# A change to a kernel

A Trainium2 kernel in raw Bass. Each change is traced through the code before it is run; then its result is given, and at the end why.

## The kernel

This version passes the check below. Parts that the changes do not touch are left out, as marked.

~~~python
import itertools
import numpy as np
from contextlib import ExitStack
import concourse.bass as bass
from concourse import mybir
F32 = mybir.dt.float32
F32R = mybir.dt.float32r
I32 = mybir.dt.int32
U32 = mybir.dt.uint32
ALU = mybir.AluOpType
ACT = mybir.ActivationFunctionType
AX = mybir.AxisListType
P = 128
B, T, M, D = 2, 1024, 2048, 512
# ... lines 15 to 17 left out
NC = D // P
# ... lines 19 to 23 left out
HT = NT // NH
# ... lines 25 to 37 left out
PASSES = 3
# ... lines 39 to 59 left out
        self.sem, self.value = sem, 0
class Signal:
    def __init__(self, on, by=1):
        self.on, self.sem, self.by, self.at = on, on.sem, by, {}
# ... lines 64 to 73 left out
    def wait_ge(self, sem, value):
        if self.seen.get(id(sem), 0) < value:
            self.seen[id(sem)] = value
            self.engine.wait_ge(sem, value)
class Steps:
    def __init__(self, engine, sem):
        self.engine, self.sem, self.value = engine, sem, 0
# ... lines 81 to 93 left out
def program(nc, t):
    ctx = ExitStack()
    with ctx:
        def signal(name, by=1):
            return Signal(Semaphore(ctx.enter_context(nc.semaphore(name))), by)
        def signals(name, n, by=1):
            return [signal(f"{name}{i}", by) for i in range(n)]
# ... lines 101 to 161 left out
        slot_i, slot_row, slot_col = (put(f"slot_{n}", [P, TOPK, HT], I32) for n in ("i", "row", "col"))
# ... lines 163 to 166 left out
        before = put("before", [P, HT + 1, E])
# ... lines 168 to 175 left out
        w_parts = {"k": [put(f"wk_{p}", [P, NC, D], F32R) for p in ("hi", "lo")],
                   "v": [put(f"wv_{p}", [P, NC, D], F32R) for p in ("hi", "lo")]}
        raw = [put(f"raw{i}", [P, NC, HALF]) for i in range(2)]
        src_parts = [[put(f"src{i}_{p}", [P, NC, HALF], F32R) for p in ("hi", "lo")] for i in range(2)]
        out_parts = [[put(f"out{i}_{p}", [P, HALF], F32R) for p in ("hi", "lo")] for i in range(2)]
        put = Shelf(nc, loop_base)
        w_parts["q"] = [put(f"wq_{p}", [P, NC, D], F32R) for p in ("hi", "lo")]
        wo, wxq = put("wo", [P, NC, D]), put("wxq", [P, NC, D])
# ... lines 184 to 191 left out
        bias_rows = {n: put(f"b{n}_row", [P, D]) for n in ("k", "v", "o", "xo")}
        same_head, head_of = put("same_head", [P, P]), put("head_of", [P, HG])
        one_tile, zero_tile = (put(f"{n}_tile", [P, NT, HG], F32R) for n in ("one", "zero"))
        bq_col = put("bq_col", [P, NG])
# ... lines 196 to 204 left out
        w_raw = {"v": put("wv_raw", [P, NC, D]), "q": put("wq_raw", [P, NC, D]), "k": raw[1],
                 "ck": k_half, "cv": Shelf(nc, v_half_at)("xwv_raw", [P, NC, D])}
        w_parts["ck"], w_parts["cv"] = w_parts["k"], w_parts["v"]
# ... lines 208 to 235 left out
        stay_of = list(itertools.accumulate(int(i > 0 and turns[i - 1][0] != n) for i, (n, _) in enumerate(turns)))
        last_of = {stay: turn for turn, stay in enumerate(stay_of)}
        first_of = {stay: last_of[stay - 1] + 1 if stay else 0 for stay in last_of}
        LAST = len(turns) - 1
        HALF_TURN = MT // 2
        def by_vector(t, s):
            return t == LAST or t == LAST - 1 and s >= HALF_TURN
        def by_fours(t, s):
            return t * MT + s < B * NG * MT - FOUR
        def four_of(t, s):
            return (t * MT + s) // FOUR % FOUR
        def chunk_of(b, mc):
            return B * NH + b * MCH + mc
# ... lines 249 to 256 stand in the diff
        part_out, v_out = signals("part_out", 2, 32), signals("v_out", 2, 16)
        ones_set = signal("ones_set")
        chunk_hi, weight_hi = signals_on("sources_hi", 2)
        chunk_lo, weight_lo = signals_on("sources_lo", 2)
        x_biased = signal("x_biased", HT)
        keys_summed, values_summed, queries_summed, kv_summed = signals_on("projections_summed", 4)
        keys_biased, keys_below, values_done, keys_done = signals_on("keys_values_done", 4)
        keys_exp, queries_above = signals_on("features_ready", 2)
        queries_below, queries_done = signals_on("queries_done", 2)
        kv_added, kv_masked = signals_on("kv_done", 2)
        heads_summed, heads_scaled = signal("heads_summed"), signal("heads_scaled")
        att_turned, att_t_done = signal("att_turned"), signal("att_t_done")
        projected, row_added = signal("projected"), signal("row_added")
        x1_done, x1_biased = signal("x1_done"), signal("x1_biased", HT)
        x1_turned, x1_t_done = signal("x1_turned"), signal("x1_t_done")
        xq_summed, x1_logits_summed = signals_on("x1_products", 2)
        ctx_k_summed = signal("ctx_k_summed")
        part_hi, part_lo = signal("part_hi"), signal("part_lo")
        ctx_v_summed, ctx_v_copied = signal("ctx_v_summed"), signal("ctx_v_copied")
        k_in = [signals(f"k_in{i}_", MCH, 16) for i in range(2)]
        q_in = signals("q_in", PLACES, 16)
        v_in = signals("v_in", VQ, 16)
        shift_in = signals("shift_in", PLACES, 32)
        ones_in, xwo_in, y_in = signals("ones_in", 2, 64), signal("xwo_in", 4 * 16), signals("y_in", NH, 16)
        parts_in = signal("parts_in", 16)
        max_scored, max_taken = signal("max_scored"), signal("max_taken")
        top_taken, inverted = signals_on("tops_inverses", 2)
        top_hi, shift_copied = signals_on("shift_parts", 2)
        shift_turned = signal("shift_turned")
        scored, exp_done = signal("scored"), signal("exp_done")
        num_summed, num_copied = signal("num_summed"), signal("num_copied")
        pair_added, divided, top_lo = signals_on("pool_done", 3)
        fours_added = signals("fours_added", FOUR, 16)
        last_pair_added = signal("last_pair_added")
        den_summed, den_copied = signal("den_summed"), signal("den_copied")
        counts_zero, router_ready, folded = signals_on("fold_done", 3)
        fold_in = signal("fold_in", 2 * 16)
        folds_summed, folds_turned = signals_on("folds_summed", 2)
        fold_copied, parts_copied = signals_on("parts_copied", 2)
        xo_summed, xo_added = signal("xo_summed"), signal("xo_added")
        shift_ready, x2_done = signal("shift_ready"), signal("x2_done")
        router_exp = signal("router_exp")
# ... lines 299 to 301 left out
        x2_out = signals("x2_out", NH, 32)
        w1_in, w2_in, b2_in = signal("w1_in", 16), signal("w2_in", 16), signals("b2_in", 2, 16)
        b1_in = signal("b1_in", 16)
        tok_ready = signal("tok_ready")
        xg_in = signals("xg_in", NS, 16)
        xe_turned, xe_split_hi, xe_split = signal("xe_turned"), signal("xe_split_hi"), signal("xe_split")
        w1_split_hi, w2_split_hi = signals_on("experts_hi", 2)
        w1_split, w2_split = signals_on("experts_split", 2)
        up_summed, hid_done = signal("up_summed"), signal("hid_done")
        hid_split_hi, hid_split = signal("hid_split_hi"), signal("hid_split")
        down_summed, eo_biased, eo_ready = signal("down_summed"), signal("eo_biased"), signal("eo_ready")
        y_added = signal("y_added", 16)
        yf_in = signals("yf_in", PIECES_Y, 16)
        final_stats, final_root = signal("final_stats"), signal("final_root")
        final_act, final_dve = signal("final_act"), signal("final_dve")
        out_done = signals("out_done", 2, 16)
# ... lines 318 to 325 stand in the diff
            "store_ones": lambda: (ones_out,),
            "split_chunk": lambda m, c: (chunk_hi, chunk_lo),
            "split_weight": lambda n, c: (weight_hi, weight_lo),
            "fetch_x": lambda b, h: (x_in[h], x_biased),
            "keys": lambda m, n: (keys_summed, keys_biased, keys_below, keys_exp),
            "values": lambda m, n: (values_summed, values_done, keys_done),
            "queries": lambda m, g: (queries_summed, queries_below, queries_above, queries_done),
            "kv": lambda m, g: (kv_summed, kv_added),
            "mask_kv": lambda b: (kv_masked,),
            "heads": lambda b, n, p: (heads_summed, heads_scaled),
            "turn_heads": lambda b, n: (att_turned, att_t_done),
# ... lines 337 to 341 left out
            "xq": lambda b, h, g: (xq_summed, part_hi, part_lo, part_out[part_slot["xq", b, h, g]]),
# ... lines 343 to 399 left out
        emptied_by = {
            "keys": keys_biased, "values": values_done, "queries": queries_above, "kv": kv_added,
            "heads": heads_scaled, "turn_heads": att_t_done, "project": row_added, "turn_x1": x1_t_done,
            "xq": part_lo, "ctx_k": part_lo, "ctx_v": ctx_v_copied, "max": max_taken, "shift": shift_copied,
# ... lines 404 to 407 left out
        SHARED = ("xq", "x1_logits", "ctx_k")
# ... lines 409 to 412 left out
        def do(stage, *key, ring=None):
            unit = (stage, *key)
            if ring is not None:
                take_bank(unit, ring.next())
            if stage in SHARED:
                s = len(part_slot) % 2
                part_slot[unit], part_before[unit], part_last[s] = s, part_last[s], unit
            plan.append(unit)
            for x in signals_of[stage](*key) if stage in signals_of else ():
                x.expect(unit if stage in SHARED and x in (part_hi, part_lo, *part_out) else key)
# ... lines 423 to 445 left out
        main_bank, side_bank = Ring(0, 1, 2, 3), Ring(4, 5, 6, 7)
        def load_chunk(m):
            if m < len(chunks):
                do("load_chunk", m)
        def split_chunk(m, c):
            if m < len(chunks):
                do("split_chunk", m, c)
        def fetch_x(b, h):
            if b < B:
                do("fetch_x", b, h)
        def linear_attention_sums(b):
            for h in range(NH):
# ... lines 458 to 465 stand in the diff
                            do("split_weight", "q", c)
                    split_chunk(m + 1, n)
                    yield
                for g in range(NG):
                    do("queries", m, g, ring=main_bank)
                    yield
                    if g == 0:
                        for gg in range(NG):
                            do("kv", m, gg, ring=main_bank)
                        if h == NH - 1:
                            do("mask_kv", b)
                        if m == B * NH - 1:
                            do("load_weight", "ck")
                            do("load_weight", "cv")
                        yield
                    elif m == B * NH - 1 and g < NG - 1:
                        for c in range(NC):
                            do("split_weight", ("ck", "cv")[g - 1], c)
        SUM_UNITS = NH * (2 * HT + NG + 1)
        def attention_rows(b):
            def stage(n):
                if 2 <= n:
                    do("project", b, n - 2, ring=side_bank)
                if 1 <= n <= NT:
                    do("turn_heads", b, n - 1, ring=side_bank)
                if n < NT:
                    for pair in range(NG // 2):
                        do("heads", b, n, pair, ring=side_bank)
            def turn_x1(h, first):
                for k in (first, first + 1):
                    do("turn_x1", b, h, k, ring=side_bank)
# ... lines 497 to 510 left out
            do("x1_logits", b, 0, ring=side_bank)
            do("xq", b, 0, 0, ring=side_bank)
# ... lines 513 to 515 left out
            for g in range(1, NG):
                do("xq", b, 0, g, ring=side_bank)
# ... lines 518 to 523 left out
            do("x1_logits", b, 1, ring=side_bank)
            for g in range(NG):
                do("xq", b, 1, g, ring=side_bank)
                yield
        ROW_UNITS = NT + 2 + NG - 1 + 2 + NG
        def context(b):
            for mc in range(MCH):
                m = chunk_of(b, mc)
                load_chunk(m + 2)
                for u in range(NG):
                    i = main_bank.next()
# ... lines 535 to 539 left out
                    i = main_bank.next()
# ... lines 541 to 550 left out
        def maxima_of(t):
            for mc in range(MCH):
                for k in range(HT):
                    for j in range(HG):
                        do("max", t, mc, k, j, ring=max_bank)
# ... lines 556 to 560 left out
        def shift(t, ring):
            do("shift", t, ring=ring)
# ... lines 563 to 593 left out
        def project_rows(b, h, part):
            for k in range(HT):
                yield WITH_PE
                do("rows", b, h, k, part, ring=next_s_bank)
        def fold_weights():
            yield WITH_PE
            do("fold", ring=next_s_bank)
            yield WITH_PE
            do("fold_turn", ring=next_s_bank)
# ... lines 603 to 605 left out
        def rows_of(b, h):
# ... lines 607 to 620 left out
            do("logits", b, h, ring=next_s_bank)
# ... lines 622 to 632 left out
            do("ranks", b, h, ring=next_s_bank)
# ... lines 634 to 641 left out
            do("table", b, h, ring=next_s_bank)
# ... lines 643 to 681 left out
                job(*key)
        def denominators(until):
            while pending and pending[0][0] <= until:
                _, t, s = pending.pop(0)
                if s == (3 if by_fours(t, 0) else 1):
                    take_bank(("den", t), DEN)
                do("den", t, s)
                if s == MT - 1:
                    do("copy_den", t)
                    divisions.extend((t, q) for q in range(PIECES))
                    divisions_from[0] = clock
# ... lines 693 to 701 stand in the diff
            do("split_weight", "k", c)
        for c in range(NC):
# ... lines 704 to 710 stand in the diff
        for _ in linear_attention_sums(0):
            pass
        together(linear_attention_sums(1), attention_rows(0), ROW_UNITS, 0, SUM_UNITS)
        together(context(0), attention_rows(1), ROW_UNITS, 0, CONTEXT_UNITS - 2 * NG)
        first_part = (*part_out, *v_out, *x1_out, ones_out, xq_summed, ctx_k_summed, ctx_v_summed, part_hi, part_lo,
                      ctx_v_copied, x_biased)
        gate("loads", *first_part)
        load_q(0)
        load_k(0, 0)
        load_q(1)
        do("one_rows", 0)
# ... lines 722 to 751 left out
        for s in range(2):
            for j in range(HG):
                do("score", 0, s, j, ring=next_score_bank)
# ... lines 755 to 769 left out
        for turn, (n, h) in enumerate(turns):
            b, g = groups[n]
            stay = stay_of[turn]
            for s in range(0, MT, 2):
# ... lines 774 to 777 left out
                def scores(units):
                    for u in units:
                        if following[0] < len(turns):
                            do("score", following[0], following[1] + u // HG, u % HG, ring=next_score_bank)
# ... lines 782 to 859 left out
        do("logits", b, h, ring=next_s_bank)
# ... lines 861 to 864 left out
        do("ranks", b, h, ring=next_s_bank)
# ... lines 866 to 870 left out
        do("table", b, h, ring=next_s_bank)
# ... lines 872 to 879 left out
        def turn_xe(e, i):
            if e < E:
                do("turn_xe", e, i, ring=xe_ring)
# ... lines 883 to 892 left out
        for e in range(E):
            do("fetch_b2", e)
            for f in range(NF):
                do("up", e, f, ring=up_ring)
# ... lines 897 to 899 left out
            for i in range(NS):
                turn_xe(e + 1, i)
                gather(e + 2, i)
                do("down", e, i, ring=down_ring)
# ... lines 904 to 917 left out
        def three_passes(left, right):
            return [(a, b_) for c in range(NC) for a, b_ in ((left[0][:, c], right[0][:, c]),
                                                             (left[0][:, c], right[1][:, c]),
                                                             (left[1][:, c], right[0][:, c]))]
        def columns(parts, cols):
            return [part[:, :, cols] for part in parts]
        def chunk_columns(m, n):
            return columns(src_parts[m % 2], slice(n * P, (n + 1) * P))
        def tile_of(n):
            return slice(n * P, (n + 1) * P)
        def summed_last(m):
            if m < B * NH:
                return queries_summed[m, NG - 1]
            b, mc = divmod(m - B * NH, MCH)
            return ctx_v_summed[b, mc, NG - 1]
# ... lines 933 to 939 stand in the diff
        def tiles_of(t):
            return slice(t % 2 * HT, (t % 2 + 1) * HT)
        def queries_of(t, rows_=slice(0, STK + SHIFT)):
            return q_stack[t % PLACES][rows_, :, :]
        def keys_of(t):
            return k_stack[stay_of[t] % 2]
        def probs_of(t, s):
            four, place = divmod(t * MT + s, FOUR)
            return probs[(four - (0, 3, 4, 7)[place]) % len(probs)]
        def out_rows(q):
            rows_of_all = t["out"].rearrange("b s d -> (b s) d")
# ... lines 951 to 956 left out
        def _(_eng):
# ... lines 958 to 962 left out
            def accumulate(out, operands, start=True, stop=True):
                for n, (lhsT, rhs) in enumerate(operands):
                    done = nc.tensor.matmul(out, lhsT, rhs, start=start and n == 0,
                                            stop=stop and n == len(operands) - 1)
                return done
            def transpose_tile(out, row):
                for c in range(NC):
                    done = nc.tensor.transpose(out[:, tile_of(c)], row[:, tile_of(c)], identity[:, :])
                return done
            def keys(m, n):
                terms = three_passes(chunk_columns(m, n), w_parts["k"])
                out = free_bank("keys", m, n)
                for c in range(NC):
                    if m == 0:
                        pe.wait_ge(*chunk_lo[m, c])
                        pe.wait_ge(*weight_lo["k", c])
                    else:
                        pe.wait_ge(*chunk_lo[m, NC - 1])
                    done = accumulate(out, terms[c * PASSES:(c + 1) * PASSES], start=c == 0, stop=c == NC - 1)
# ... lines 982 to 989 stand in the diff
                accumulate(out, three_passes(columns(w_parts["q"], tile_of(g)), src_parts[m % 2])) \
                    .then_inc(queries_summed.sem, 1)
            def kv_sums(m, g):
                out = free_bank("kv", m, g)
                pe.wait_ge(*keys_done[m, HT - 1])
                pe.wait_ge(*ones_set[()])
                accumulate(out[:, 0:P + 1], [(k_half[:, n, tile_of(g)], v_half[:, n, g, :]) for n in range(HT)]) \
                    .then_inc(kv_summed.sem, 1)
            def heads(b, n, pair):
                out = free_bank("heads", b, n, pair)
                pe.wait_ge(*kv_masked[b])
                pe.wait_ge(*queries_done[b * NH + n // HT, NG - 1])
                for k in range(2):
                    g = 2 * pair + k
                    done = accumulate(out[:, k * (P + HG):(k + 1) * (P + HG)], [(q_t[:, g, tile_of(n)], kv[:, g, :])])
# ... lines 1005 to 1010 left out
            def project(b, n):
                out = free_bank("project", b, n)
                pe.wait_ge(*att_t_done[b, n])
                pe.wait_ge(*w_in["o"]["o"])
                accumulate(out, [(att_t[:, g, :], wo[:, g, :]) for g in range(NG)]).then_inc(projected.sem, 1)
# ... lines 1016 to 1019 left out
            def xq(b, h, g):
                out = free_bank("xq", b, h, g)
                pe.wait_ge(*x1_t_done[b, h, HT - 1])
                pe.wait_ge(*w_in["xq"]["xq"])
                accumulate(out, [(wxq[:, c, tile_of(g)], x1_t[:, c, :]) for c in range(NC)]).then_inc(xq_summed.sem, 1)
# ... lines 1025 to 1040 left out
            def fold_turn():
# ... lines 1042 to 1044 left out
                for g in range(NG):
                    accumulate(out[:, g * E:(g + 1) * E], [(log_parts[:, tile_of(g)], selector[:, :])])
                accumulate(out[:, NG * E:(NG + 1) * E], [(ones[:, :], router_pad[:, c, 1:1 + E]) for c in range(NC)])
                accumulate(out[:, (NG + 1) * E:(NG + 2) * E], [(ones[:, :], router_scaled[:, c, :]) for c in range(NC)]) \
                    .then_inc(folds_turned.sem, 1)
            def ctx_k_terms(b, mc, u):
                return three_passes(columns(w_parts["k"], tile_of(u)), src_parts[chunk_of(b, mc) % 2])
            def ctx_k_first(b, mc, u):
                out = free_bank("ctx_k", b, mc, u)
                pe.wait_ge(*chunk_lo[chunk_of(b, mc), NC - 1])
                pe.wait_ge(*weight_lo["cv", NC - 1])
                terms = ctx_k_terms(b, mc, u)
                accumulate(out, terms[:len(terms) // 2], stop=False)
            def ctx_k(b, mc, u):
                terms = ctx_k_terms(b, mc, u)
                accumulate(bank(bank_of["ctx_k", b, mc, u]), terms[len(terms) // 2:], start=False) \
                    .then_inc(ctx_k_summed.sem, 1)
            def ctx_v_terms(b, mc, u):
                return three_passes(chunk_columns(chunk_of(b, mc), u), w_parts["v"])
            def ctx_v_first(b, mc, u):
                out = free_bank("ctx_v", b, mc, u)
                terms = ctx_v_terms(b, mc, u)
                accumulate(out, terms[:len(terms) // 2], stop=False)
            def ctx_v(b, mc, u):
                terms = ctx_v_terms(b, mc, u)
                accumulate(bank(bank_of["ctx_v", b, mc, u]), terms[len(terms) // 2:], start=False) \
                    .then_inc(ctx_v_summed.sem, 1)
            def max_scores(t, mc, k, j):
# ... lines 1073 to 1078 left out
                nc.tensor.matmul(out, queries_of(t)[:, j, tile_of(k)],
# ... lines 1080 to 1087 left out
            def score(t, s, j):
# ... lines 1089 to 1095 left out
                nc.tensor.matmul(out, keys_of(t)[0:STK + SHIFT, j, tile_of(s)], queries_of(t)[:, j, :],
# ... lines 1097 to 1128 left out
            def rows_first(b, h, k):
                out = free_bank("rows", b, h, k, LATE)
                pe.wait_ge(*xo_added[b, h, k, EARLY])
                accumulate(out, [(identity[:, :], y_nat[:, k, :])], stop=False)
            def rows(b, h, k, part):
# ... lines 1134 to 1139 left out
                accumulate(out, [(heads_t[:, g, tile_of(h * HT + k)], xwo[:, g, :]) for g in gs], start=part != LATE) \
                    .then_inc(xo_summed.sem, 1)
            def parts_first(b, h):
                out = free_bank("parts", b, h)
                pe.wait_ge(*parts_in[b, h])
                accumulate(out, [(identity[:, :], log_parts[:, :])], stop=False)
# ... lines 1146 to 1152 left out
            def logits(b, h):
                out = free_bank("logits", b, h)
                pe.wait_ge(*parts_copied[b, h])
                for k in range(HT):
                    done = accumulate(out[:, k * E:(k + 1) * E], [(log_parts[:, tile_of(k)], selector[:, :])])
                done.then_inc(logits_summed.sem, 1)
            def ranks(b, h):
# ... lines 1160 to 1162 left out
                accumulate(out[:, 0:HT * E], [(earlier[:, :], ms[:, :, :].rearrange("p n e -> p (n e)"))], stop=False)
                pe.wait_ge(*before_ready[b, h])
                accumulate(out[:, 0:HT * E], [(ones[:, :], before[:, 0:HT, :].rearrange("p n e -> p (n e)"))],
                           start=False).then_inc(ranks_summed.sem, 1)
            def table_sums(b, h):
                out = free_bank("table", b, h)
                for k in range(TOPK):
                    pe.wait_ge(*hot_ready[b, h, k])
                    done = accumulate(out[:, 0:2 * COLS],
# ... lines 1172 to 1178 left out
            def up(e, f):
# ... lines 1180 to 1184 left out
                terms = [(w[:, c, tile_of(f)], x[:, c]) for c in range(NC)
                         for w, x in ((w1_hi, xe_hi), (w1_hi, xe_lo), (w1_lo, xe_hi))]
                for n, (w, x) in enumerate(terms):
                    for h in range(2):
                        done = nc.tensor.matmul(pairs[first][:, h, 0:HC], w, x[:, h * HC:(h + 1) * HC],
                                                start=n == 0, stop=n == len(terms) - 1)
                done.then_inc(up_summed.sem, 1)
            def down(e, i):
# ... lines 1193 to 1195 left out
                for f in range(NF):
                    pe.wait_ge(*hid_split[e, f])
                    done = accumulate(out, [(a[:, f, tile_of(i)], w[:, f, :])
# ... lines 1199 to 1201 left out
            here = {"keys": keys, "values": values, "queries": queries, "kv": kv_sums, "heads": heads,
                    "turn_heads": turn_heads, "project": project, "turn_x1": turn_x1, "xq": xq,
# ... lines 1204 to 1213 left out
        def _(_eng):
# ... lines 1215 to 1221 left out
                step.settle(V.memset(zero_tile[:, :, :].bitcast(F32), 0.0))
                V.memset(v_half[:, :, :, P:P + 1], 1.0).then_inc(ones_set.sem, 1)
            def split_chunk(m, c):
                dve.wait_ge(*chunk_hi[m, c])
                hi, lo = src_parts[m % 2]
                V.tensor_tensor(lo[:, c, :], raw[m % 2][:, c, :], hi[:, c, :].bitcast(F32), ALU.subtract) \
                    .then_inc(chunk_lo.sem, 1)
            def split_weight(name, c):
                dve.wait_ge(*weight_hi[name, c])
                hi, lo = w_parts[name]
                V.tensor_tensor(lo[:, c, :], w_raw[name][:, c, :], hi[:, c, :].bitcast(F32), ALU.subtract) \
# ... lines 1233 to 1239 stand in the diff
                dve.wait_ge(*keys_biased[m, n])
# ... lines 1241 to 1246 stand in the diff
                V.tensor_tensor(v_half[:, n, :, 0:P], bank(bank_of["values", m, n]).rearrange("p (g e) -> p g e", g=NG),
                                bias_rows["v"][:, :].rearrange("p (g e) -> p g e", g=NG), ALU.add) \
                    .then_inc(values_done.sem, 1)
                dve.wait_ge(*keys_exp[m, n])
                V.scalar_tensor_tensor(k_half[:, n, :], pre[s][:, :], 0.0, low[s][:, :], ALU.max, ALU.add) \
                    .then_inc(keys_done.sem, 1)
# ... lines 1253 to 1258 stand in the diff
                dve.wait_ge(*queries_above[m, g])
                if b:
                    dve.wait_ge(*heads_summed[b - 1, (h + 1) * HT - 1, NG // 2 - 1])
                dve.wait_ge(*weight_lo["q", NC - 1])
                V.tensor_tensor(q_t[:, g, h * HALF:(h + 1) * HALF], pre[s][:, :], low[s][:, :], ALU.add) \
                    .then_inc(queries_done.sem, 1)
            def kv_sums(m, g):
                got = bank(bank_of["kv", m, g])[:, 0:P + 1]
                dve.wait_ge(*kv_summed[m, g])
                if m % NH == 0:
# ... lines 1269 to 1280 left out
            def heads(b, n, pair):
# ... lines 1282 to 1289 left out
                for k in range(2):
                    g = 2 * pair + k
                    done = V.tensor_tensor(att[n % 2][:, tile_of(g)].rearrange("p (h e) -> p h e", h=HG),
# ... lines 1293 to 1296 left out
            def tile_statistics(row, n):
                step.settle(V.bn_stats(stats[:, :], row))
                step.settle(V.bn_aggr(mean_var[:, n, :], stats[:, :]))
            def project(b, n):
                row = x_nat[n // HT][:, n % HT, :]
                dve.wait_ge(*projected[b, n])
                dve.wait_ge(*x_biased[b, n // HT])
                V.tensor_tensor(row, bank(bank_of["project", b, n]), row, ALU.add).then_inc(row_added.sem, 1)
                dve.wait_ge(*row_added[b, n])
                tile_statistics(row, n % HT)
# ... lines 1307 to 1374 left out
            def rows(b, h, k, part):
                row = y_nat[:, k, :]
# ... lines 1377 to 1389 left out
                V.tensor_tensor(row, bank(bank_of["rows", b, h, k, part]), row, ALU.add).then_inc(xo_added.sem, 1)
                if part != EARLY:
# ... lines 1392 to 1394 left out
                    tile_statistics(row, k)
# ... lines 1396 to 1490 left out
            def turn_xe(e, i):
                dve.wait_ge(*xe_split_hi[e, i])
                V.tensor_tensor(xe_lo[:, :, tile_of(i)],
                                bank(bank_of["turn_xe", e, i]).rearrange("p (c n) -> p c n", c=NC),
                                xe_hi[:, :, tile_of(i)].bitcast(F32), ALU.subtract).then_inc(xe_split.sem, 1)
# ... lines 1496 to 1541 left out
            here = {"gate_loop": pass_gate, "gate_second": pass_gate, "gate_experts": pass_gate, "gate_tail": pass_gate,
                    "fill_ones": fill_ones, "split_chunk": split_chunk, "split_weight": split_weight, "keys": keys,
                    "values": values, "queries": queries, "kv": kv_sums, "mask_kv": mask_kv, "heads": heads,
                    "project": project, "norm1": norm1, "max": take_max, "shift_high": shift_high,
                    "xq": lambda *key: split_part("xq", *key), "ctx_k": lambda *key: split_part("ctx_k", *key),
# ... lines 1547 to 1556 left out
        def _(_eng):
# ... lines 1558 to 1563 left out
                if m >= 2:
                    act.wait_ge(*summed_last(m - 2))
                S.activation(src_parts[m % 2][0][:, c, :], raw[m % 2][:, c, :], ACT.Copy).then_inc(chunk_hi.sem, 1)
            def split_weight(name, c):
                act.wait_ge(*weight_landed(name, c))
                if name in ("ck", "cv"):
                    act.wait_ge(*weight_free(name))
                S.activation(w_parts[name][0][:, c, :], w_raw[name][:, c, :], ACT.Copy).then_inc(weight_hi.sem, 1)
            def keys(m, n):
                s = n % 2
                act.wait_ge(*keys_below[m, n])
# ... lines 1575 to 1581 stand in the diff
                    .then_inc(queries_above.sem, 1)
            def turn_heads(b, n):
                act.wait_ge(*att_turned[b, n])
                if b or n:
                    act.wait_ge(*projected[b, n - 1] if n else projected[b - 1, NT - 1])
                S.activation(att_t[:, :, :].rearrange("p g n -> p (g n)"), bank(bank_of["turn_heads", b, n]), ACT.Copy) \
                    .then_inc(att_t_done.sem, 1)
            def turn_x1(b, h, k):
                act.wait_ge(*x1_turned[b, h, k])
                if b or h:
                    act.wait_ge(*xq_summed[b, h - 1, NG - 1] if h else xq_summed[b - 1, NH - 1, NG - 1])
                S.activation(x1_t[:, :, tile_of(k)],
# ... lines 1594 to 1601 left out
            def xq(b, h, g):
                split_part(xq_summed[b, h, g], ("xq", b, h, g))
# ... lines 1604 to 1660 left out
            def x2(b, h, k):
                row = y_nat[:, k, :]
                act.wait_ge(*shift_ready[b, h])
                late = ("rows", b, h, k, LATE)
                S.activation(row, bank(bank_of[late]) if late in bank_of else row, ACT.Identity, bias=neg_shift[:, k:k + 1], scale=rs_y[:, k:k + 1]) \
# ... lines 1666 to 1675 left out
            def turn_xe(e, i):
# ... lines 1677 to 1679 left out
                S.activation(xe_hi[:, :, tile_of(i)],
# ... lines 1681 to 1712 left out
            here = {"gate_loop": pass_gate, "gate_second": pass_gate, "gate_experts": pass_gate, "gate_tail": pass_gate,
                    "split_chunk": split_chunk, "split_weight": split_weight, "keys": keys, "queries": queries,
                    "turn_heads": turn_heads, "turn_x1": turn_x1, "xq": xq, "ctx_k": ctx_k, "ctx_v": ctx_v,
# ... lines 1716 to 1724 left out
        def _(_eng):
            pool, G = Waits(nc.gpsimd), nc.gpsimd
            def load_consts():
                for tile, src in ((identity, t["identity"]), (same_head, t["same_head"]), (head_of, t["head_of"]),
                                  (ones, t["ones"]), (expert_no, t["expert_no"]),
                                  (expert_base, t["expert_base"]), (token_no, t["token_no"]),
                                  (selector, t["selector"]), (first_lane, t["first_lane"]),
                                  (empty_row, t["empty_row"])):
                    G.dma_start(tile[:, :], src).then_inc(const_in.sem, 16)
                G.dma_start(router_bias[:, :], t["L0_ffn_router_b"].partition_broadcast(P)).then_inc(const_in.sem, 16)
                G.dma_start(router_pad[:, :, :], t["router_pad"].rearrange("(c p) e -> p c e", p=P)) \
                    .then_inc(const_in.sem, 16)
                G.dma_start(x2_rows[NTOK:, :], t["zeros"]).then_inc(scratch_init.sem, 16)
                G.dma_start(y_rows[NTOK:, :], t["zeros"]).then_inc(scratch_init.sem, 16)
            def pass_gate(name):
                for at in gates[name]:
# ... lines 1741 to 1747 stand in the diff
            def add_head(t, s, j):
                a, b = probs_of(t, s - 1), probs_of(t, s)
                pool.wait_ge(*exp_done[t, s, j])
                pool.wait_ge(*num_summed[t, s - 1])
                G.tensor_tensor(a[:, j, :], a[:, j, :], b[:, j, :], ALU.add).then_inc(pair_added.sem, 1)
            def add_four(t, s):
                pool.wait_ge(*pair_added[t, s, HG - 1])
                G.dma_start(probs_of(t, s - 1)[:, :, :], probs_of(t, s - 3)[:, :, :], accum_op=ALU.add) \
# ... lines 1756 to 1761 stand in the diff
            def shift_low(t):
                pool.wait_ge(*top_hi[t])
                G.tensor_tensor(max_parts[:, t % 2, 1], top[:, tiles_of(t), :].rearrange("p q j -> p j q"),
                                max_parts[:, t % 2, 0], ALU.subtract) \
                    .then_inc(top_lo.sem, 1)
            def divide(t, k):
                n, h = turns[t]
                b, g = groups[n]
                pool.wait_ge(*num_copied[t])
                pool.wait_ge(*inverted[t, (k + 1) * SHARE - 1])
                if k == 0 and b:
                    pool.wait_ge(*xo_summed[b - 1, h, HT - 1, WHOLE])
                G.tensor_tensor(heads_t[:, g, h * HALF + k * P:h * HALF + (k + 1) * P],
                                num_c[t % 2][:, tile_of(k)], den_c[:, tile_of(k)], ALU.mult).then_inc(divided.sem, 1)
# ... lines 1776 to 1813 left out
                    "gather": gather, "down": down}
            for stage, *key in plan:
                if stage in here:
                    here[stage](*key)
        @block.sync
        def _(_eng):
            sp, Q = Waits(nc.sync), nc.sync
            def pass_gate(name):
                for at in gates[name]:
                    sp.wait_ge(*at)
            def load_first(c):
# ... lines 1825 to 1837 stand in the diff
                Q.dma_start(tile[:, :, :], t[src].rearrange("(c p) n -> p c n", p=P)).then_inc(w_in[name].sem, 16)
            def load_chunk(m):
                if m == 1:
                    sp.wait_ge(*weight_lo["k", NC - 1])
                else:
                    sp.wait_ge(*chunk_lo[m - 2, NC - 1])
                Q.dma_start(raw[m % 2][:, :, :], chunks[m].rearrange("(c p) n -> p c n", p=P)) \
                    .then_inc(chunk_in[m % 2].sem, 16)
            def store_ones():
                sp.wait_ge(*ones_set[()])
                for rows_of_parts, tile in ((one_row_parts, one_tile), (zero_row_parts, zero_tile)):
                    Q.dma_start(rows_of_parts.rearrange("r (p n) -> (r p) n", n=NT * HG),
                                tile[:, :, :].rearrange("p n j -> p (n j)").bitcast(F32)).then_inc(ones_out.sem, 16)
            def fetch_x(b, h):
# ... lines 1852 to 1854 left out
                else:
                    sp.wait_ge(*weight_lo["q" if h else "v", NC - 1])
                Q.dma_start(x_nat[h][:, :, :], t["x"][b][h * HALF:(h + 1) * HALF, :]
                            .rearrange("(n p) d -> p n d", p=P)).then_inc(x_in[h].sem, 16)
            def store_x1(b, h):
                first = b * T + h * HALF
                sp.wait_ge(*x1_biased[b, h])
                Q.dma_start(x1_rows[first:first + HALF, :].rearrange("(n p) d -> p n d", p=P), x_nat[h][:, :, :]) \
                    .then_inc(x1_out[h].sem, 16)
            def store_parts(unit, dest):
                s = part_slot[unit]
                sp.wait_ge(*part_lo[unit])
                for part, tile in enumerate(out_parts[s]):
                    Q.dma_start(dest[part], tile[:, :].bitcast(F32)).then_inc(part_out[s].sem, 16)
            def xq(b, h, g):
                store_parts(("xq", b, h, g), q_parts[b, g, :, :, h * HALF:(h + 1) * HALF])
            def x1_logits(b, h):
# ... lines 1872 to 1874 left out
                for cols in (slice(0, HALF // 2), slice(HALF // 2, HALF)):
                    Q.dma_start(x1_logit_parts[b, h][:, cols], out_parts[s][0][:, cols].bitcast(F32)) \
# ... lines 1877 to 1879 left out
            def ctx_v(b, mc, u):
                s = u % 2
                sp.wait_ge(*ctx_v_copied[b, mc, u])
                Q.dma_start(v_rows[b, :, :, mc * HT + u, :].rearrange("g p e -> p g e"),
                            pre[s][:, :].rearrange("p (g e) -> p g e", g=NG)).then_inc(v_out[s].sem, 16)
            def load_k(stay, c, i):
# ... lines 1886 to 1890 left out
                Q.dma_start(dst[i * DH:(i + 1) * DH], part).then_inc(k_in[stay % 2][c].sem, 16)
            def load_q(t, i):
# ... lines 1893 to 1897 left out
                if i < PARTS:
                    part = q_parts[b, g, int(i == 2), :, h * HALF:(h + 1) * HALF].rearrange("(j r) m -> r j m", r=DH)
                    Q.dma_start(queries_of(t, slice(i * DH, (i + 1) * DH)).bitcast(F32), part).then_inc(landed, 16)
                else:
                    Q.dma_start(queries_of(t, slice(STK, STK + SHIFT)).bitcast(F32),
                                zero_row_parts.rearrange("r (j m) -> r j m", j=HG)).then_inc(landed, 16)
            def load_v(stay, c):
# ... lines 1905 to 1908 left out
                Q.dma_start(v_grp[:, tiles, :], v_rows[b, g][:, tiles, :]).then_inc(v_in[c].sem, 16)
            def one_rows(n):
                for j in range(HG):
                    Q.dma_start(k_stack[n][STK:STK + SHIFT, j, :].bitcast(F32), one_row_parts).then_inc(ones_in[n].sem, 16)
            def load_shift(t):
                sp.wait_ge(*shift_copied[t])
                sp.wait_ge(*max_taken[t, MCH - 1, HT - 1, HG - 1])
                for part in range(SHIFT):
                    Q.dma_start(queries_of(t, slice(STK + part, STK + part + 1)).bitcast(F32)
# ... lines 1918 to 1920 left out
            def load_fold():
                Q.dma_start(y_nat[:, :, :], t["xwo"].rearrange("(c p) n -> p c n", p=P)).then_inc(fold_in.sem, 16)
                Q.dma_start(bxo_cols[:, :], t["bxo_cols"]).then_inc(fold_in.sem, 16)
            def load_xwo():
                Q.dma_start(xwo[:, :, :], t["xwo_t"].rearrange("(c p) n -> p c n", p=P)).then_inc(xwo_in.sem, 16)
                for tile, src in ((earlier, t["earlier"]), (lane_no, t["lane_no"]), (col_no, t["col_no"])):
                    Q.dma_start(tile[:, :], src).then_inc(xwo_in.sem, 16)
            def fetch_parts(b, h):
# ... lines 1929 to 1932 left out
                Q.dma_start(log_parts[:, :], x1_logit_parts[b, h]).then_inc(parts_in.sem, 16)
            def fetch_rows(b, h):
# ... lines 1935 to 1941 left out
                Q.dma_start(y_nat[:, :, :], x1_rows[first:first + HT * P, :].rearrange("(n p) d -> p n d", p=P)) \
                    .then_inc(y_in[h].sem, 16)
            def store_x2(b, h):
                first = (b * NT + h * HT) * P
                sp.wait_ge(*x2_done[b, h, HT - 1])
                for rows_of_all in (x2_rows, y_rows):
                    Q.dma_start(rows_of_all[first:first + HT * P, :].rearrange("(n p) d -> p n d", p=P),
                                y_nat[:, :, :]).then_inc(x2_out[h].sem, 16)
            def fetch_w1(e):
# ... lines 1951 to 1956 left out
                Q.dma_start(w1_raw[:, :, :], t["L0_ffn_w1"][e].rearrange("(c p) f -> p c f", p=P)).then_inc(w1_in.sem, 16)
            def fetch_w2(e):
                if e:
                    sp.wait_ge(*w2_split[e - 1, NF - 2])
                Q.dma_start(w2_raw[:, :, :], t["L0_ffn_w2"][e].rearrange("(c p) d -> p c d", p=P)).then_inc(w2_in.sem, 16)
            def fetch_b1():
                Q.dma_start(b1c[:, :, :], t["b1_cols"]).then_inc(b1_in.sem, 16)
            def fetch_b2(e):
                if e >= 2:
                    sp.wait_ge(*eo_biased[e - 2, NS - 1])
                Q.dma_start(b2s[e % 2][:, :], t["L0_ffn_b2"][e].partition_broadcast(P)).then_inc(b2_in[e % 2].sem, 16)
            def fetch_y(q):
                sp.wait_ge(*y_added.now())
                first = q * TILES_Y
                Q.dma_start(yf[:, first:first + TILES_Y, :], y_rows[first * P:(first + TILES_Y) * P, :]
                            .rearrange("(n p) d -> p n d", p=P)).then_inc(yf_in[q].sem, 16)
            def final_dve_rows(q):
# ... lines 1974 to 1980 stand in the diff
                    "fetch_parts": fetch_parts, "x1_logits": x1_logits,
                    "store_x2": store_x2, "fetch_w1": fetch_w1, "fetch_w2": fetch_w2, "fetch_b1": fetch_b1,
                    "fetch_b2": fetch_b2, "fetch_y": fetch_y, "final_dve": final_dve_rows}
            for stage, *key in plan:
                if stage in here:
                    here[stage](*key)
            sp.wait_ge(*out_done[1].now())
def kernel(**inputs):
    import concourse.bacc as _bacc
    from concourse.bass_utils import run_bass_kernel_spmd as _run
    arrays = {n: np.ascontiguousarray(inputs[n]) for n in (
        "x", "L0_attn_bk", "L0_attn_bv", "L0_attn_bo", "L0_xattn_bo",
# ... lines 1993 to 1995 left out
    arrays["bq_cols"] = np.ascontiguousarray(np.reshape(inputs["L0_attn_bq"], (NG, P)).transpose(1, 0))
    arrays["b1_cols"] = np.ascontiguousarray(np.reshape(inputs["L0_ffn_b1"], (E, NF, P)).transpose(2, 0, 1))
    for short, name in (("wq_t", "L0_attn_Wq"), ("wk_t", "L0_attn_Wk"), ("wv_t", "L0_attn_Wv"),
                        ("wo_t", "L0_attn_Wo"), ("xwq_t", "L0_xattn_wq"), ("xwk_t", "L0_xattn_wk"),
# ... lines 2000 to 2018 left out
    arrays["bxo_cols"] = np.ascontiguousarray(np.reshape(inputs["L0_xattn_bo"], (NC, P)).transpose(1, 0))
# ... lines 2020 to 2028 left out
~~~

## The check

Each version is built for the chip and then run in the instruction-level simulator with its race detector on. The run must end, and the outputs must be finite and agree with the reference within bounds. A version can fail by a data race, a semaphore race, a deadlock, NaN or inf, wrong values, a read of memory that it has not written, or a refusal by the build. The simulator fills memory that was never written with NaN and refuses most reads of bytes that still belong to an earlier tile. The race detector takes semaphore waits and drains, with what follows from them, as order. Queue order serves between TensorE's matmuls and transposes, except in the row-tile case below; on another engine it does not order a compute instruction's write after an earlier compute instruction's read, whatever the distance. It also counts as data races, when nothing orders them, two engines on one PSUM bank and 32-partition quadrant, reads included; two matmuls from different row tiles of one tiling mode into one bank and quadrant; and two Pool instructions in which different Q7 cores both read or both write the same 16 partitions, the cores being counted from each operand's start partition. A wait on an engine's compute instruction covers its earlier compute instructions. Most reads of SBUF or PSUM bytes last written under another tensor's name are refused, padding included.

## Change 1, to the kernel above

~~~diff
--- before.py
+++ after.py
@@ -249,8 +249,9 @@
         const_in = signal("const_in", 12 * 16)
         scratch_init = signal("scratch_init", 2 * 16)
         x_first, wk_first = signals("x_first", NC, 16), signals("wk_first", NC, 16)
-        bias_in = signal("bias_in", 5 * 16)
-        w_in = {n: signal(f"w{n}_in", 16) for n in ("v", "q", "o", "xq", "ck", "cv")}
+        wv_first = signals("wv_first", NC, 16)
+        bias_in = {n: signal(f"b{n}_in", 16) for n in ("k", "v", "q", "o", "xo")}
+        w_in = {n: signal(f"w{n}_in", 16) for n in ("q", "o", "xq", "ck", "cv")}
         chunk_in = signals("chunk_in", 2, 16)
         ones_out = signal("ones_out", 32)
         x_in, x1_out = signals("x_in", NH, 16), signals("x1_out", NH, 16)
@@ -318,8 +319,9 @@
         dve_step, pool_step = (ctx.enter_context(nc.semaphore(n)) for n in ("dve_step", "pool_step"))
         signals_of = {
             "load_consts": lambda: (const_in, scratch_init),
-            "load_bias": lambda: (bias_in,),
+            "load_bias": lambda n: (bias_in[n],),
             "load_first": lambda c: (x_first[c], wk_first[c]),
+            "load_values": lambda c: (wv_first[c],),
             "load_weight": lambda n: (w_in[n],),
             "load_chunk": lambda m: (chunk_in[m % 2],),
             "fill_ones": lambda: (ones_set,),
@@ -458,8 +460,12 @@
                 m = b * NH + h
                 load_chunk(m + 2)
                 for n in range(HT):
-                    do("keys", m, n, ring=main_bank)
-                    yield
+                    if m or n != 1:
+                        do("keys", m, n, ring=main_bank)
+                        yield
+                    if (m, n) == (0, 0):
+                        do("keys", 0, 1, ring=main_bank)
+                        yield
                     do("values", m, n, ring=main_bank)
                     if m == 0 and n == 1:
                         for c in range(NC):
@@ -693,9 +699,12 @@
         do("load_consts")
         for c in range(NC):
             do("load_first", c)
-        do("load_bias")
-        do("load_weight", "v")
+        for c in range(NC):
+            do("load_values", c)
+        do("load_bias", "k")
+        do("load_bias", "v")
         do("load_weight", "q")
+        do("load_bias", "q")
         do("fill_ones")
         for c in range(NC):
             do("split_chunk", 0, c)
@@ -704,7 +713,9 @@
             do("split_weight", "v", c)
         load_chunk(1)
         do("load_weight", "o")
+        do("load_bias", "o")
         do("load_weight", "xq")
+        do("load_bias", "xo")
         do("store_ones")
         fetch_x(0, 0)
         fetch_x(0, 1)
@@ -933,7 +944,7 @@
         def chunk_landed(m, c):
             return x_first[c][c] if m == 0 else chunk_in[m % 2][m]
         def weight_landed(name, c):
-            return wk_first[c][c] if name == "k" else w_in[name][name]
+            return wk_first[c][c] if name == "k" else wv_first[c][c] if name == "v" else w_in[name][name]
         def weight_free(name):
             last = B * NH - 1
             return {"ck": keys_summed, "cv": values_summed}[name][last, HT - 1]
@@ -982,8 +993,11 @@
                 done.then_inc(keys_summed.sem, 1)
             def values(m, n):
                 out = free_bank("values", m, n)
-                pe.wait_ge(*weight_lo["v", NC - 1])
-                accumulate(out, three_passes(chunk_columns(m, n), w_parts["v"])).then_inc(values_summed.sem, 1)
+                terms = three_passes(chunk_columns(m, n), w_parts["v"])
+                for c in range(NC):
+                    pe.wait_ge(*weight_lo["v", c])
+                    done = accumulate(out, terms[c * PASSES:(c + 1) * PASSES], start=c == 0, stop=c == NC - 1)
+                done.then_inc(values_summed.sem, 1)
             def queries(m, g):
                 out = free_bank("queries", m, g)
                 pe.wait_ge(*weight_lo["q", NC - 1])
@@ -1233,7 +1247,9 @@
                     .then_inc(weight_lo.sem, 1)
             def keys(m, n):
                 s = n % 2
-                dve.wait_ge(*bias_in[()])
+                dve.wait_ge(*bias_in["k"]["k"])
+                if m or n >= 2:
+                    dve.wait_ge(*keys_done[(m, n - 2) if n >= 2 else (m - 1, HT - 2 + n)])
                 dve.wait_ge(*keys_summed[m, n])
                 V.tensor_tensor(pre[s][:, :], bank(bank_of["keys", m, n]), bias_rows["k"][:, :], ALU.add) \
                     .then_inc(keys_biased.sem, 1)
@@ -1241,6 +1257,7 @@
                 V.tensor_scalar(low[s][:, :], pre[s][:, :], 0.0, None, ALU.min).then_inc(keys_below.sem, 1)
             def values(m, n):
                 s = n % 2
+                dve.wait_ge(*bias_in["v"]["v"])
                 dve.wait_ge(*values_summed[m, n])
                 if m:
                     dve.wait_ge(*kv_summed[m - 1, NG - 1])
@@ -1253,6 +1270,7 @@
             def queries(m, g):
                 s = g % 2
                 b, h = divmod(m, NH)
+                dve.wait_ge(*bias_in["q"]["q"])
                 dve.wait_ge(*queries_summed[m, g])
                 V.tensor_scalar(low[s][:, :], bank(bank_of["queries", m, g]), bq_col[:, g:g + 1], 0.0,
                                 ALU.add, ALU.min).then_inc(queries_below.sem, 1)
@@ -1575,7 +1593,7 @@
                 S.activation(low[s][:, :], low[s][:, :], ACT.Exp).then_inc(keys_exp.sem, 1)
             def queries(m, g):
                 s = g % 2
-                act.wait_ge(*bias_in[()])
+                act.wait_ge(*bias_in["q"]["q"])
                 act.wait_ge(*queries_below[m, g])
                 S.activation(low[s][:, :], low[s][:, :], ACT.Exp)
                 S.activation(pre[s][:, :], bank(bank_of["queries", m, g]), ACT.Relu, bias=bq_col[:, g:g + 1]) \
@@ -1741,7 +1759,7 @@
                     pool.wait_ge(*at)
             def fetch_x(b, h):
                 pool.wait_ge(*x_in[h][b, h])
-                pool.wait_ge(*bias_in[()])
+                pool.wait_ge(*bias_in["o"]["o"])
                 for k in range(HT):
                     G.tensor_tensor(x_nat[h][:, k, :], x_nat[h][:, k, :], bias_rows["o"][:, :], ALU.add) \
                         .then_inc(x_biased.sem, 1)
@@ -1756,6 +1774,7 @@
                     .then_inc(fours_added[four_of(t, s)].sem, 16)
             def store_x1(b, h):
                 pool.wait_ge(*x1_turned[b, h, HT - 1])
+                pool.wait_ge(*bias_in["xo"]["xo"])
                 for k in range(HT):
                     G.tensor_tensor(x_nat[h][:, k, :], x_nat[h][:, k, :], bias_rows["xo"][:, :], ALU.add) \
                         .then_inc(x1_biased.sem, 1)
@@ -1825,13 +1844,16 @@
                 rows_of_chunk = tile_of(c)
                 Q.dma_start(raw[0][:, c, :], chunks[0][rows_of_chunk, :]).then_inc(x_first[c].sem, 16)
                 Q.dma_start(w_raw["k"][:, c, :], t["wk_t"][rows_of_chunk, :]).then_inc(wk_first[c].sem, 16)
-            def load_bias():
-                for n in ("k", "v", "o"):
-                    Q.dma_start(bias_rows[n][:, :], t[f"L0_attn_b{n}"].partition_broadcast(P)).then_inc(bias_in.sem, 16)
-                Q.dma_start(bias_rows["xo"][:, :], t["L0_xattn_bo"].partition_broadcast(P)).then_inc(bias_in.sem, 16)
-                Q.dma_start(bq_col[:, :], t["bq_cols"]).then_inc(bias_in.sem, 16)
+            def load_values(c):
+                Q.dma_start(w_raw["v"][:, c, :], t["wv_t"][tile_of(c), :]).then_inc(wv_first[c].sem, 16)
+            def load_bias(n):
+                if n == "q":
+                    Q.dma_start(bq_col[:, :], t["bq_cols"]).then_inc(bias_in[n].sem, 16)
+                else:
+                    row = t["L0_xattn_bo"] if n == "xo" else t[f"L0_attn_b{n}"]
+                    Q.dma_start(bias_rows[n][:, :], row.partition_broadcast(P)).then_inc(bias_in[n].sem, 16)
             def load_weight(name):
-                src, tile = {"v": ("wv_t", w_raw["v"]), "q": ("wq_t", w_raw["q"]), "o": ("wo_t", wo),
+                src, tile = {"q": ("wq_t", w_raw["q"]), "o": ("wo_t", wo),
                              "xq": ("xwq_t", wxq), "ck": ("xwk_t", w_raw["ck"]), "cv": ("xwv_t", w_raw["cv"])}[name]
                 if name in ("ck", "cv"):
                     sp.wait_ge(*kv_summed[B * NH - 1, NG - 1])
@@ -1974,7 +1996,7 @@
                 sp.wait_ge(*final_dve[q])
                 Q.dma_start(out_rows(q), yf[:, q * TILES_Y:(q + 1) * TILES_Y, :]).then_inc(out_done[1].sem, 16)
             here = {"gate": pass_gate, "gate_second": pass_gate, "gate_sp": pass_gate, "gate_tail": pass_gate,
-                    "load_first": load_first, "load_bias": load_bias, "load_weight": load_weight,
+                    "load_first": load_first, "load_values": load_values, "load_bias": load_bias, "load_weight": load_weight,
                     "load_chunk": load_chunk, "store_ones": store_ones, "fetch_x": fetch_x, "store_x1": store_x1, "xq": xq,
                     "ctx_k": ctx_k, "ctx_v": ctx_v, "load_k": load_k, "load_q": load_q, "load_v": load_v,
                     "one_rows": one_rows, "load_shift": load_shift, "load_fold": load_fold, "load_xwo": load_xwo, "fetch_rows": fetch_rows,
~~~

### Trace

1. Hunks in order.
 - Signals: four `wv_first`, five `bias_in[n]`, and `w_in` loses "v". That is 4+5+5 semaphores where there were 1+6, so +7.
 - `signals_of`: `load_bias` takes n, `load_values` is new.
 - Sum plan: for m=0, `keys(0,1)` moves ahead of `values(0,0)`, which shifts main-ring banks.
 - Start plan: four `load_values`, then bias k, v, weight q, bias q. Biases o and xo follow their weights, after `load_chunk(1)`.
 - `weight_landed`: "v" uses `wv_first[c][c]`.
 - PE `values`: waits and accumulates per c.
 - DVE `keys`: bias k wait and a `keys_done` wait. DVE `values` and `queries`: bias v and q waits.
 - ACT `queries`: bias q. Pool `fetch_x`: bias o. Pool `store_x1`: bias xo.
 - SP: `load_values`, `load_bias(n)`, `load_weight` without v, and the dispatch entry.

2. New semaphores. Key ("k",) is registered through `do("load_bias", "k")` and read as `bias_in["k"]["k"]`, the form `w_in[name][name]` has. `wv_first[c][c]` matches `x_first[c][c]`. Each carries one DMA of 16, so no in-flight DMA can fill another's count; the Trainium skill (DMA: Bandwidth & Descriptors) says the full 16 means all data landed. The printed declarations come to roughly 150 against the 256 on the core, of which some are reserved. Some dimensions are unprinted.

3. Plan for m=0, with HT=4 (HALF 512 over 128). n=0: keys(0,0), keys(0,1), values(0,0). n=1: no keys, values(0,1), four q splits. n=2 and n=3: keys, values. Every unit appears once. Yields stay at eight for this part. For m≥1 the first branch always runs and the second never does, so `SUM_UNITS` still holds where `together` uses it (b=1).

4. Shared semaphores. `keys_biased, keys_below, values_done, keys_done` share one DVE semaphore. Plan values: biased(0,0)=1, below=2, biased(0,1)=3, below=4, values_done(0,0)=5, keys_done(0,0)=6, values_done(0,1)=7, keys_done(0,1)=8, biased(0,2)=9. DVE emits by the same plan, in this order inside each handler, so thresholds match. On PE `keys_summed` and `values_summed` also follow the plan. Each such semaphore has a single engine incrementing it.

5. Banks. Ring 0..3: keys(0,0)=0, keys(0,1)=1, values(0,0)=2, values(0,1)=3, keys(0,2)=0, values(0,2)=1, keys(0,3)=2, values(0,3)=3. The total of eight leaves the queries phase where it was. `emptied_by` names `keys_biased` and `values_done`: keys(0,2) needs biased(0,0)=1, values(0,2) needs biased(0,1)=3, keys(0,3) needs values_done(0,0)=5. The body of `free_bank` is left out; `take_bank` follows the plan, and the table covers each of these predecessor stages.

6. Does keys(0,2) overwrite `pre[0]` while values(0,0) still reads it? On DVE values(0,0) reads `pre[0]` and `low[0]` in `V.scalar_tensor_tensor`, and then come values(0,1) and the splits. Formerly keys(0,1) stood between, and its `keys_biased` self-wait covered the read; that cover is gone. The new line waits `keys_done[(m, n - 2)...]` = keys_done[0,0]=6 before the write, which closes this one.

7. keys(0,3) writes `pre[1]` after values(0,1) read it: keys_done[0,1]=8 lies below keys(0,2)'s self-wait for 9, covered. Writes to `low[s]` follow the `keys_biased[m,n]` self-wait, which covers all earlier DVE work. ACT's exp on `low[0]` was already waited for through `keys_exp[0,0]` in values(0,0), so the later `low[0]` write is ordered after it too.

8. keys(1,0): index (0, 4-2+0) = keys_done[0,2], an expected key. The last reader of `pre[0]` there is queries(0,2)'s add. queries(0,3) on DVE waits `queries_above[0,3]`, and ACT waited for `queries_below[0,3]`, a DVE instruction after that add. The chain covers it. keys(1,1) writes `pre[1]` after keys(1,0)'s self-wait. The m=3 trip has the same shape.

9. Do values(0,0) and values(0,1), now nearly adjacent, clash? They write `v_half[:, 0]` and `v_half[:, 1]`, `k_half[:, 0]` and `k_half[:, 1]`, and read `pre[0]` and `pre[1]`: disjoint. `pre[1]` was completed under keys(0,1)'s self-wait, and `low[1]` arrives through `keys_exp[0,1]`.

10. PE `values`. `terms[c*3:(c+1)*3]` holds exactly the three passes of c, the grouping keys uses. Start is only on c=0's first matmul, stop only on c=3's last, so the 12-term sum is unchanged. Weight slices for c are ordered by `weight_lo["v", c]`. Chunk slices: keys(0,0) on PE waited every `chunk_lo[0,c]`, and for m≥1 keys(m,n) waits `chunk_lo[m,3]` before values(m,n). A single `then_inc` sits on `done`.

11. Weight v loading. Rows `tile_of(c)` of `wv_t` into `w_raw["v"][:, c, :]` equal the removed "(c p) n -> p c n". ACT's split waits `wv_first[c]`, and DVE's waits `weight_hi["v",c]`, which follows ACT's wait. The later `fetch_x` wait on `weight_lo["v", NC-1]` still follows all four splits.

12. Bias readers. DVE keys read row k, with its wait. DVE values read row v, with its wait before the add. DVE and ACT queries read `bq_col`, and each waits q. Pool `fetch_x` reads o and `store_x1` reads xo, each waiting for its own. Every tile's reader visible in print thus has its own DMA wait. Rows have the same shapes and sources as before; xo still takes `L0_xattn_bo`.

13. Can it hang? SP issues first loads, v chunks, biases k and v, weight q and bias q with no wait. `load_chunk(1)` waits for `weight_lo["k",3]`, which depends only on first loads. Then o, xo, `store_ones` (needs `ones_set`), fetch_x(0,0) (v splits), fetch_x(0,1) (q splits). Before the q splits DVE needs PE sums, biases k and v and chunk 1, all issued by then. PE's values(0,1) uses a fresh bank. The Pool wait for o is met by a DMA placed before `fetch_x` in SP's queue. No cycle.

14. Reuse of the bias tiles in the loop. Their readers finish before signals such as `x_biased` and the x1 stores that `first_part` gates; each DMA was waited for by its reader, so the split semaphores leave no unawaited write.

15. Weighing. No fault emerged. The riskiest access is keys(0,2)'s write of `pre[0]` after values(0,0)'s read, closed by the new `keys_done` wait; next is the per-c weight read, closed by `weight_lo["v", c]`. The unseen `free_bank` and semaphore total leave a small remainder. The version is expected to pass.

Verdict before the run: it passes the check (chance of passing: 92 in 100).

### Result

The version passed the check. It also gave the right result on a Trainium2 chip.

## Why change 1 passed

A near version failed with a data race:

~~~text
RaceCondition: Single-core race (core 0)
WRITE(pre0_145) without proper synchronization with prior op READ(pre0_145) which is DVE instruction #21, but this WRITE is only synchronized with DVE instructions through #19.
Prior Instruction I-11170 : DVE TensorScalarPtr wait:S[features_ready]>=1 out=[dt.float32@k_half_121_set:[[2048, 128], [1, 512]]] in=[dt.float32@pre0_145_set:[[512, 128], [1, 512]], 0, dt.float32@low0_127_set:[[512, 128], [1, 512]]] op0=AluOpType.max reverse0=False op1=AluOpType.add reverse1=False apply_transpose=False is_tensor_scalar_addr=False is_scalar_tensor_tensor=True is_tensor_tensor_scan=False negate_second_output=False  update:S[keys_values_done]++1
[cut]
~~~

From that version to this one:

~~~diff
--- before.py
+++ after.py
@@ -1249,4 +1249,6 @@
                 s = n % 2
                 dve.wait_ge(*bias_in["k"]["k"])
+                if m or n >= 2:
+                    dve.wait_ge(*keys_done[(m, n - 2) if n >= 2 else (m - 1, HT - 2 + n)])
                 dve.wait_ge(*keys_summed[m, n])
                 V.tensor_tensor(pre[s][:, :], bank(bank_of["keys", m, n]), bias_rows["k"][:, :], ALU.add) \
~~~

The easiest place to break was the first reuse of `pre[0]`. The plan now runs keys(0,0), keys(0,1), values(0,0), values(0,1), keys(0,2). The `V.scalar_tensor_tensor` of values(0,0) reads `pre[0]`, and keys(0,2) overwrites it. In the old order keys(0,1) stood between them, and its wait on its own `keys_biased` covered that read. Moving keys(0,1) forward removed the cover.

The near version lacked only `dve.wait_ge(*keys_done[...])`. Its message names the reader: DVE #21, reading `pre0_145` and `low0_127`, writing `k_half_121`, waiting for `features_ready` >= 1. That fits values(0,0) with `keys_exp[0,0]`. The message does not name the writer; likely it is keys(0,2)'s `V.tensor_tensor`. Order "only through #19" fits too: before it, values(0,1) waits for `keys_exp[0,1]`, which ACT issues after `keys_below[0,1]`. That instruction comes just before values(0,0)'s two, so it is #19.

With the added line, keys(0,2) waits for `keys_done[0,0]`. The deciding rule comes from the stated check: outside TensorE, queue order does not order a compute instruction's write after an earlier compute instruction's read. The message confirms it. Whether the unguarded write would go wrong on a chip is not run.

The trace in hindsight. Step 6 decided it: it found that the move of keys(0,1) removed the cover, and closed the risk with keys_done[0,0]=6. Steps 4 and 5 recount correctly (values 1 to 9; banks 0,1,2,3,0,1,2,3), as does the +7 of step 1. Step 2's "roughly 150" is an estimate with unprinted dimensions; steps 5 and 13 rest partly on the left-out `free_bank` and `take_bank`, and step 14 on left-out loop layout and gates, without listing the readers of every bias row. The pass settles the semaphore supply, bank waits and absence of a hang for this version.

To carry over. When a stage of a double-buffered chain is moved earlier, list which later buffer writes relied on its self-waits to cover earlier reads. On the Vector engine under this check, each such write needs a wait or an explicit drain that covers the last reader of that buffer.
